# A change to a kernel

A Trainium2 kernel in raw Bass. Each change is traced through the code before it is run; then its result is given, and at the end why.

## The inputs

From the reference program:

~~~python
kernel_name = 'mk_flamingo_gated_d2_seqx_r8_51db41'
~~~

The reference program's inputs, by name, type and shape:

~~~text
x: float32 [4, 256, 256]
ctx_1024: float32 [4, 256, 128]
g_xattn: float32 [2]
g_ffn: float32 [2]
L0_xattn_in_proj_w: float32 [256, 128]
L0_xattn_conv_w: float32 [256, 4]
L0_xattn_conv_b: float32 [256]
L0_xattn_x_proj_w: float32 [40, 256]
L0_xattn_dt_proj_w: float32 [256, 8]
L0_xattn_dt_proj_b: float32 [256]
L0_xattn_A_log: float32 [256, 16]
L0_xattn_D: float32 [256]
L0_ffn_sw1: float32 [2, 256, 176]
L0_ffn_sb1: float32 [2, 176]
L0_ffn_sw2: float32 [2, 176, 256]
L0_ffn_sb2: float32 [2, 256]
L0_ffn_rw1: float32 [32, 256, 176]
L0_ffn_rb1: float32 [32, 176]
L0_ffn_rw2: float32 [32, 176, 256]
L0_ffn_rb2: float32 [32, 256]
L0_ffn_router_w: float32 [256, 32]
L0_ffn_router_b: float32 [32]
L1_xattn_Wq: float32 [128, 128]
L1_xattn_bq: float32 [128]
L1_xattn_Wk: float32 [128, 128]
L1_xattn_bk: float32 [128]
L1_ffn_Wr: float32 [16, 256]
L1_ffn_bias: float32 [16]
L1_ffn_Wg: float32 [16, 256, 128]
L1_ffn_Wu: float32 [16, 256, 128]
L1_ffn_Wd: float32 [16, 128, 256]
L1_ffn_sWg: float32 [256, 128]
L1_ffn_sWu: float32 [256, 128]
L1_ffn_sWd: float32 [128, 256]
~~~

## The kernel

This version passes the check below. Parts that the changes do not touch are left out, as marked.

~~~python
from contextlib import ExitStack
import concourse.bass as bass
from concourse import mybir
from concourse.alu_op_type import AluOpType as ALU
F32 = mybir.dt.float32
BF16 = mybir.dt.bfloat16
F16 = mybir.dt.float16
I32 = mybir.dt.int32
U32 = mybir.dt.uint32
ACT = mybir.ActivationFunctionType
AX = mybir.AxisListType
P = 128
EPS_LN = 1e-5
class MambaSemaphores:
    def __init__(self, new):
# ... lines 16 to 30 left out
        self.wcv_made = new("wcv_made")
# ... lines 32 to 43 left out
        self.th_made = new("th_made")
        self.u_made = new("u_made")
# ... lines 46 to 48 left out
        self.parts_made = new("parts_made")
# ... lines 50 to 52 left out
        self.exp_made = new("exp_made")
        self.ln_made = new("ln_made")
        self.w_made_1 = new("w_made_1")
        self.low_made = new("low_made")
        self.low_added = new("low_added")
        self.delta_made = new("delta_made")
# ... lines 59 to 68 left out
        self.inflow_made = new("inflow_made")
        self.scanned = new("scanned")
# ... lines 71 to 186 left out
def flamingo_two_layer_kernel(nc, io, out):
    B, L, DM = io["x"].shape
    DC = io["ctx_1024"].shape[2]
    DI = io["L0_xattn_in_proj_w"].shape[0]
    TAPS = io["L0_xattn_conv_w"].shape[1]
    DR = io["L0_xattn_dt_proj_w"].shape[1]
    DS = io["L0_xattn_A_log"].shape[1]
# ... lines 194 to 197 left out
    T = B * L
    NT = T // P
    HH = H0 // 2
    TILES0 = (T * K0 + E0 * (P - 1)) // P
    TILES1 = (T * K1 + E1 * (P - 1)) // P
    CH = 2 * L
    NB = DS * 2
# ... lines 205 to 207 left out
    MAIN, MID, LATE = 18, 5, 7
# ... lines 209 to 213 left out
    with ExitStack() as stack:
# ... lines 215 to 218 left out
        bank = stack.enter_context(nc.psum_tensor("bank", [P, 8, 512], F32))
# ... lines 220 to 224 left out
        eye3 = sb("eye3", [P, NB], BF16)
        before = sb("before", [P, P], BF16)
# ... lines 227 to 271 left out
        ln_v = sb("ln_v", [P, 4, CH], on=r1a)
# ... lines 273 to 295 left out
        exp_v = sb("exp_v", [P, 4, CH], on=r2)
        th = sb("th", [P, 2, CH], on=r2)
        ln_late = sb("ln_late", [P, 2, CH], on=r2)
# ... lines 299 to 305 left out
        cu = sb("cu", [P, 2, T], on=r3)
        delta = sb("delta", [P, 2, T], on=r3)
        du = sb("du", [P, 2, T], on=r3)
        sz = sb("sz", [P, NT, DM], on=r3)
        bcp = sb("bcp", [P, T], BF16, on=r3)
        cw = sb("cw", [P, 2, TAPS], on=r3)
        cb = sb("cb", [P, 2], on=r3)
        hcb = sb("hcb", [P, 2], on=r3)
# ... lines 314 to 322 left out
        wcv = sb("wcv", [P, 2, TAPS, DC], on=r3a)
        wip = sb("wip", [P, 2, DC], on=r3a)
        wcT = sb("wcT", [P, TAPS, 2, P], on=r3a)
        xpw = sb("xpw", [DR + NB, DI], on=r3a)
# ... lines 327 to 335 left out
        part = sb("part", [P, CH], on=r3)
# ... lines 337 to 409 left out
        def cols(p):
            return slice(p * CH, (p + 1) * CH)
# ... lines 412 to 443 left out
        def choice_slots(ly, k):
# ... lines 445 to 447 left out
            late = [xg_late[:, n, 0:DM] for n in range(LATE)]
            if ly.i == 0:
                return {2: late + extra[1:], 3: main[0:NT], 4: main[NT:2 * NT],
                        5: main[2 * NT:] + middle + extra[:1]}[k]
            return (main[NT:2 * NT], main[2 * NT:] + middle + extra[:1])[k]
        def slots_freed(ly, k):
            size = RINGS[ly.i]
            last = {n: max(t for t in range(ly.tiles) if t % size == n) for n in range(min(size, ly.tiles))}
            middle, late = range(MAIN, MAIN + MID), range(MAIN + MID, MAIN + MID + LATE)
            if ly.i == 0:
                used = {2: [*late], 3: range(NT), 4: range(NT, 2 * NT), 5: [*range(2 * NT, MAIN), *middle]}[k]
# ... lines 459 to 500 left out
        CONV_BANK = (5, 6, 7, 0)
# ... lines 502 to 520 left out
        def _(sp):
            for dst, src in (
                (wip[:], io["L0_xattn_in_proj_w"].rearrange("(h p) d -> p h d", p=P)),
                (cw[:], io["L0_xattn_conv_w"].rearrange("(h p) k -> p h k", p=P)),
# ... lines 525 to 546 left out
            def load_w1(q):
                e = slice(q * quarter, (q + 1) * quarter)
                sp.dma_start(w1[:, e].rearrange("p e k h -> p (e k) h"),
                             io["L0_ffn_rw1"][e].rearrange("e (k p) h -> p (e k) h", p=P)).then_inc(s.w1_in, 16)
            def load_w2(q):
                e = slice(q * quarter, (q + 1) * quarter)
# ... lines 553 to 594 left out
            for ly in layers:
# ... lines 596 to 619 left out
                if ly.i == 0:
# ... lines 621 to 624 left out
                    for e in (slice(0, E1 // 2), slice(E1 // 2, E1)):
# ... lines 626 to 635 left out
        def _(pool):
# ... lines 637 to 648 left out
            const(pool.memset(bcp[0:NB], 0.0))
            for q in range(1, 4):
                const(pool.affine_select(out=eye3[:], in_=eye3[:], compare_op=ALU.not_equal, fill=1.0, base=-NB * q,
                                         pattern=[[-1, NB]], channel_multiplier=1))
            const(pool.memset(ones16[:], 1.0))
            const(pool.affine_select(out=before[:], in_=ones16[:], compare_op=ALU.is_gt, fill=0.0, base=0,
                                     pattern=[[1, P]], channel_multiplier=-1))
            const(pool.iota(iota_i[:], pattern=[[1, P]], base=0, channel_multiplier=0))
            const(pool.tensor_copy(iota_f[:], iota_i[:]))
            const(pool.tensor_copy(iota_h[:], iota_i[:]))
            const(pool.tensor_scalar(drop[:], ident[:], float(-ROW_TOP), None, ALU.mult))
            const(pool.iota(count_i[:], pattern=[[P, 1 + NT]], base=0, channel_multiplier=1))
            const(pool.tensor_copy(tokid[:], count_i[:]))
            const(pool.tensor_scalar(minus_tok[:], tokid[:, 1:], -1.0, None, ALU.mult))
            const(pool.memset(shTA[64:HH + 1], 1.0))
            assert made[0] == N_CONSTS
            pool.wait_ge(s.var_made, 1)
            pool.tensor_tensor(rstd[:], vareps[:], minus_half[:], ALU.pow).then_inc(s.rstd_made, 1)
            def low_part(q):
                pool.wait_ge(s.w_made_1, q + 1)
# ... lines 669 to 688 stand in the diff
                low_part(q)
            def step(p, t, slot):
                for h in range(2):
                    if h == 0:
                        pool.wait_ge(s.b_copied, t + 1)
                    if t >= 2:
                        pool.wait_ge(s.scanned, 2 * (t - 2) + h + 1)
                    if t in (0, DS):
                        pool.wait_ge(s.du_made, 2 * p + h + 1)
                    pool.tensor_tensor(inflow[:, slot, h], du[:, h, cols(p)], b_sb[:, slot],
                                       ALU.mult).then_inc(s.inflow_made, 1)
            for p in range(2):
                if p == 0:
                    for i in range(DS):
                        step(p, i, i % 2)
                        late_softplus(i)
                else:
                    for i in range(DS):
                        if i == 6:
                            pool.wait_ge(norm.early_var, 1)
                            pool.tensor_tensor(rstd[:, 0:NT // 2], vareps[:, 0:NT // 2], minus_half[:, 0:NT // 2],
                                               ALU.pow).then_inc(norm.std_found, NT // 2)
                        step(p, DS + i, i % 2)
            pool.wait_ge(s.x1_made, 4)
            pool.memset(shT_late[64:HH + 1], 1.0).then_inc(a.shT_ones, 1)
            for ly in layers:
# ... lines 715 to 743 left out
                for k in range(ly.K):
                    for j in range(NT):
# ... lines 746 to 748 left out
                        if k < ly.direct:
# ... lines 750 to 754 left out
                            pool.indirect_dma_start(xs[:, j, :], None, ly.y_rows, rows,
                                                    compute_op=ALU.add).then_inc(lp.acc_in[j], 16)
# ... lines 757 to 763 left out
                                                    ).then_inc(lp.gathered[t % R], 16)
        @block.scalar
        def _(act):
            act.wait_ge(s.consts, 4)
            act.activation(std[:, 0:1], minus_half[:, 0:1], ACT.Tanh)
            act.wait_ge(s.wcT_psum, 2)
            act.wait_ge(s.wcT_made, 1)
            act.copy(flat(wcT, CH, CH), bank[:, 3]).then_inc(s.wcT_made, 1)
            for i in range(2):
                act.wait_ge(s.ctxT_psum, i + 1)
                act.copy(ctxT[:, 2 * i:2 * i + 2, TAPS - 1:],
                         bank[:, i].rearrange("p (b l) -> p b l", b=2)).then_inc(s.ctxT_made, 1)
            act.wait_ge(s.gates_in, 32)
            act.activation(gates[:], gates_raw[:], ACT.Tanh).then_inc(s.gates_made, 1)
            act.wait_ge(s.mamba_in, 96)
            act.activation(a_exp[:], a_log[:], ACT.Exp).then_inc(s.a_made, 1)
            act.wait_ge(s.a_made, 1)
            act.mul(a_neg[:], a_exp[:], -1.0).then_inc(s.a_made, 1)
            act.wait_ge(s.hcb_made, 1)
            def tanh_u(q):
                h = q % 2
# ... lines 785 to 795 stand in the diff
            def projected(p):
                act.wait_ge(s.xp_psum, p + 1)
                act.copy(dtl[:], bank[0:DR, XP_BANK[p]]).then_inc(s.dtl_made, 1)
                if p >= 1:
                    act.wait_ge(s.parts_made, 3 * p)
                act.copy(part16[:], bank[:, XP_BANK[p]]).then_inc(s.hi_made, 1)
                act.copy(bcp[NB:2 * NB, cols(p)], bank[NB:2 * NB, XP_BANK[p]]).then_inc(s.hi_made, 1)
            def falling_exp(q):
                h = q % 2
                act.wait_ge(s.dpre_psum, q + 1)
                act.activation(exp_v[:, q], bank[:, DT_BANK[q]], ACT.Abs, bias=dtb[:, h:h + 1]).then_inc(s.abs_made, 1)
                act.wait_ge(s.abs_made, q + 1)
                act.activation(exp_v[:, q], exp_v[:, q], ACT.Exp, scale=-1.0).then_inc(s.exp_made, 1)
            def rising_part(q):
                h = q % 2
                act.activation(delta[:, h, cols(q // 2)], bank[:, DT_BANK[q]], ACT.Relu,
# ... lines 812 to 818 stand in the diff
            tanh_z(1)
            tanh_z(2)
            projected(0)
            tanh_z(3)
            falling_exp(0)
            falling_exp(1)
            rising_part(0)
            rising_part(1)
# ... lines 827 to 838 stand in the diff
                    if t >= 1:
                        act.wait_ge(s.scanned, 2 * (t - 1) + h + 1)
                    act.activation(decay_of(h)[:, :, 1:],
                                   delta[:, h, cols(p)].rearrange("p (b l) -> p b l", b=2)[:, :, 1:],
                                   ACT.Exp, scale=a_of[:, h, bass.ds(m, 1), slot]).then_inc(s.decay_made, 1)
            act.wait_ge(s.region_free, 1)
            act.wait_ge(s.a_made, 2)
            def shared_hidden(n):
                em, c = n % 4, n // 4
                act.wait_ge(layers[0].s.sh_psum, n + 1)
                if c:
                    act.wait_ge(a.shT_ones, 1)
                act.activation((shTA, shT_late)[c][0:HH, em], bank[0:HH, HIDDEN_BANK[n]], ACT.Relu,
                               bias=sb1[:, em // 2, em % 2:em % 2 + 1]).then_inc(layers[0].s.sh_made, 1)
            for i in range(DS):
                step(0, i, i // 2, i % 2)
                if i == 0:
                    tanh_u(2)
# ... lines 857 to 869 stand in the diff
                if 9 <= i <= 11:
                    for c in ((0, 1), (2,), (3,))[i - 9]:
                        act.wait_ge(a.qk_psum, c + 1)
                        act.activation((qT, kT)[c // 2][:, cols(c % 2)], bank[:, (0, 7)[c % 2]], ACT.Identity,
                                       bias=bqk[:, c // 2:c // 2 + 1]).then_inc(a.qk_made, 1)
                if 12 <= i <= 14:
                    act.wait_ge(s.low_made, 4)
                    for b in ((0, 1), (2,), (3,))[i - 12]:
                        act.wait_ge(a.e_psum, b + 1)
                        act.copy(flat(att, 2 * L, b * 2 * L), bank[:, (0, 7)[b % 2]]).then_inc(a.e_copied, 1)
            for i in range(DS):
                step(1, DS + i, i // 2, i % 2)
                if i in (7, 8):
                    act.wait_ge(norm.early_var, 2)
                    for j in (2 * (i - 7), 2 * (i - 7) + 1):
                        act.activation(xnA[:, j, :], xs[:, j, :], ACT.Identity, bias=shift0[:, j:j + 1],
                                       scale=rstd[:, j:j + 1]).then_inc(norm.normed, 1)
                if i == 9:
                    for half in range(2):
                        act.wait_ge(norm.turned_psum, 2 * half + 2)
                        act.copy(xnTA[:, :, half * 2 * P:(half + 1) * 2 * P].rearrange("p k (j t) -> p j k t", j=2),
                                 bank[:, 5 + half].rearrange("p (j k t) -> p j k t", j=2, k=2)).then_inc(norm.turned, 2)
                if i == 11:
                    act.wait_ge(s.b1_psum, 1)
                    act.copy(b1T[:], bank[0:HH, 5, 2 * P:2 * P + 2 * E0].rearrange("p (k e) -> p k e", k=2)
# ... lines 895 to 897 left out
            def deviation(n):
                j = norm_order[n - 1][1]
                act.wait_ge(norm.var_found, n)
                act.activation(std[:, j:j + 1], meanvar[:, j, 1:2], ACT.Sqrt, bias=eps[:]).then_inc(norm.std_found, 1)
            def turned(n):
                j = n - 1
                act.wait_ge(norm.turned_psum, n)
                act.copy(xnT[:, :, j * P:(j + 1) * P],
                         bank[:, LATE_TURN_BANK[n], 0:DM].rearrange("p (k t) -> p k t", k=2)
                         ).then_inc(norm.turned, 1)
            def shared_tanh(c):
                act.wait_ge(layers[1].s.sh_psum, 2 * c + 1)
                act.activation(sh_tanh[:, cols(c)], bank[:, 3], ACT.Tanh, scale=0.5).then_inc(a.sh_gated, 1)
            def act_choice(ly, n):
                ls, (j, k) = ly.s, by_act[ly.i][n]
                slot = map_slot(ly, j, k)
                if n >= ACT_SLOTS:
                    act.wait_ge(ls.map_used, map_number(ly, *by_act[ly.i][n - ACT_SLOTS]))
                act.activation(slot_hot[:, slot, :], iota_f[:], ACT.Abs, bias=ly.slot_f[:, j, k:k + 1],
                               scale=-1.0).then_inc(a.act_hot_made, 1)
                act.wait_ge(a.act_hot_made, act_hots(ly, n) + 1)
                act.activation(slot_hot[:, slot, :], slot_hot[:, slot, :], ACT.Relu, bias=tokid[:, j + 1:j + 2],
                               scale=minus_tok[:, j:j + 1]).then_inc(a.act_hot_made, 1)
            for ly in layers:
                ls = ly.s
                if ly.i == 1:
                    for i in range(STAGE):
                        j1, j2 = i - 1, i - 2
                        if j2 >= 0:
                            act.wait_ge(norm.shifted, j2 + 1)
                            act.activation(xn[:, j2, :], xs[:, j2, :], ACT.Identity, bias=shift1[:, j2:j2 + 1],
                                           scale=rstd[:, j2:j2 + 1]).then_inc(norm.normed, 1)
                        if i < NT:
# ... lines 931 to 933 left out
                            act.copy(flat(xgT, 2 * P, i % 2 * 2 * P), bank[:, 1 + i % 2, 0:2 * P]).then_inc(a.raw_made, 1)
                            deviation(norm_count("attention", i))
                        if j2 >= 0:
                            act.wait_ge(norm.turned_psum, NT + j2 + 1)
                            act.copy(xnT[:, :, j2 * P:(j2 + 1) * P],
# ... lines 939 to 967 left out
                def transpose_out(t):
# ... lines 969 to 971 left out
                    act.copy(flat(xgT, 2 * P, (t % 2) * 2 * P), bank[:, t % 2, 0:2 * P]).then_inc(lp.xgT_made, 1)
                def hidden_out(t):
# ... lines 974 to 977 left out
                    if ly.i == 0:
                        for k in range(2):
                            act.activation(hidT[0:HH, t % 2, k], bank[0:HH, 4 + t % 2, k * P:(k + 1) * P], ACT.Relu,
                                           bias=b1T[0:HH, k, bass.ds(e, 1)]).then_inc(lp.hidT_made, 1)
                        n = softmax_turned(t)
                        if n is not None:
                            act.copy(attT[:, n // 2, :, n % 2 * P:(n % 2 + 1) * P],
                                     bank[:, 4 + t % 2, 2 * P:4 * P].rearrange("p (k r) -> p k r", k=2)
                                     ).then_inc(a.attT_made, 1)
                    else:
                        act.copy(hidT[:, t % 2, 0], bank[:, 4 + t % 2, 0:P]).then_inc(lp.hidT_made, 2)
# ... lines 989 to 992 left out
                def softmax_part(t):
                    n, at = divmod(t - SOFT_AT, SOFT_STEP)
                    if at == 1 and 0 <= n < 2 * B:
                        act.wait_ge(a.neg_made, n + 1)
                        act.activation(att[:, n, :], att[:, n, :], ACT.Exp, bias=att_neg[:, n:n + 1],
                                       accum_out=att_sum[:, n:n + 1]).then_inc(a.aexp_made, 1)
                transpose_out(0)
                for t in range(ly.tiles):
# ... lines 1001 to 1004 left out
                    if ly.i == 1:
# ... lines 1006 to 1008 left out
                        act.activation(gate_th[:, t % 2], bank[:, 2 + t % 2, 0:H1], ACT.Tanh,
                                       scale=0.5).then_inc(lp.gate_made, 1)
# ... lines 1011 to 1016 left out
        def _(pe):
            pe.wait_ge(s.consts, 2)
            for k in range(TAPS):
                for h in range(2):
                    c = (k % 2) * 2 + h
                    pe.wait_ge(s.wcv_made, 2 * k + h + 1)
                    mm = pe.transpose(bank[:, 2 + k // 2, c * P:(c + 1) * P], wcv[:, h, k, :], ident[:])
# ... lines 1024 to 1030 left out
            def conv(q, taps):
                p, h = q // 2, q % 2
                for k in taps:
                    mm = pe.matmul(bank[:, CONV_BANK[q]], wcT[:, k, h, :], ctxT[:, 2 * p:2 * p + 2, k:k + L],
# ... lines 1035 to 1037 left out
            def projections(p):
                pe.wait_ge(s.u_made, 2 * p + 2)
                for h in range(2):
                    mm = pe.matmul(bank[:, XP_BANK[p]], wxT[:, h, :], cu[:, h, cols(p)], start=h == 0, stop=h == 1)
# ... lines 1042 to 1051 left out
            for h in range(2):
                pe.transpose(bank[:, 4, h * (DR + NB):(h + 1) * (DR + NB)], xpw[:, h * P:(h + 1) * P],
                             ident[0:DR + NB, 0:DR + NB])
# ... lines 1055 to 1067 left out
            def broadcast_b(p, t, m, slot):
                if not (isinstance(t, int) and t < 1):
                    pe.wait_ge(s.b_copied, t)
                pe.matmul(bank[:, 1], pick[:, bass.ds(m, 1), slot].to_broadcast([P, P]), bcp[:, cols(p)],
                          start=True, stop=True).then_inc(s.b_bcast, 1)
            def broadcast_c(p, t, m, slot):
                if not (isinstance(t, int) and t < 1):
                    pe.wait_ge(s.prod_made, 2 * t)
                pe.matmul(bank[:, 3], pick[:, bass.ds(m + DS // 2, 1), slot].to_broadcast([P, P]), bcp[:, cols(p)],
                          start=True, stop=True).then_inc(s.c_bcast, 1)
            def ysum(p, t, slot, stop=False):
                for h in range(2):
                    pe.wait_ge(s.prod_made, 2 * t + h + 1)
                    pe.matmul(bank[:, Y_BANK[p][h]], ident[:], prod[:, slot, h], start=False,
                              stop=stop).then_inc(s.y_summed, 1)
            def start_y(p):
                for h in range(2):
                    pe.matmul(bank[:, Y_BANK[p][h]], dg[:, h, :], cu[:, h, cols(p)], start=True, stop=False)
# ... lines 1086 to 1094 left out
            pe.wait_ge(s.parts_made, 3)
# ... lines 1096 to 1112 left out
                    mm.then_inc(a.wqkT_psum, 1)
                if 8 <= i <= 10:
                    pe.wait_ge(a.wqkT_made, 2)
                    for c in ((0, 1), (2,), (3,))[i - 8]:
                        if c >= 2:
                            pe.wait_ge(a.qk_made, c - 1)
                        p = c % 2
                        pe.matmul(bank[:, (0, 7)[c % 2]], wqkT[:, c // 2, :], ctxT[:, 2 * p:2 * p + 2, TAPS - 1:],
                                  start=True, stop=True).then_inc(a.qk_psum, 1)
                if 11 <= i <= 13:
                    pe.wait_ge(a.qk_made, 4)
                    for b in ((0, 1), (2,), (3,))[i - 11]:
                        if b >= 2:
                            pe.wait_ge(a.e_copied, b - 1)
                        for n in (2 * b, 2 * b + 1):
                            mm = pe.matmul(bank[:, (0, 7)[b % 2], n % 2 * L:(n % 2 + 1) * L], qT[:, n * P:(n + 1) * P],
                                           kT[:, b * L:(b + 1) * L], start=True, stop=True)
                        mm.then_inc(a.e_psum, 1)
            def late_channels(i):
                if i == 1:
# ... lines 1133 to 1141 stand in the diff
                j = n - 1
                for k in range(2):
                    mm = pe.transpose(bank[:, 5 + j // 2, (j % 2 * 2 + k) * P:(j % 2 * 2 + k + 1) * P],
                                      xnA[:, j, k * P:(k + 1) * P], ident[:])
                mm.then_inc(norm.turned_psum, 1)
            def early_logits():
                pe.wait_ge(norm.turned, NT // 2)
                for j in range(NT // 2):
                    for k in range(2):
                        mm = pe.matmul(bank[:, LOGIT_BANKS[0][0], j * E0:(j + 1) * E0], xnTA[:, k, j * P:(j + 1) * P],
                                       router0[:, k, :], start=k == 0, stop=k == 1)
                mm.then_inc(layers[0].s.logits_psum, 1)
            def hidden_half(n, k):
                ls = layers[0].s
                em, c = n % 4, n // 4
                if k == 0 and n >= 1 and HIDDEN_BANK[n] == HIDDEN_BANK[n - 1]:
                    pe.wait_ge(ls.sh_made, n)
                elif k == 0 and n >= 2 and HIDDEN_BANK[n] == HIDDEN_BANK[n - 2]:
                    pe.wait_ge(ls.sh_made, n - 1)
                mm = pe.matmul(bank[0:HH, HIDDEN_BANK[n]], sw1[:, em // 2 * 2 + k, em % 2 * HH:(em % 2 + 1) * HH],
                               xnTA[:, k, :] if c == 0 else xnT[:, k, cols(1)], start=k == 0, stop=k == 1)
                if k == 1:
                    mm.then_inc(ls.sh_psum, 1)
            for i in range(DS - 2):
                broadcast_b(0, i + 2, (i + 2) // 2, i % 2)
                late_channels(i)
                attention_matrices(i)
# ... lines 1169 to 1174 stand in the diff
            broadcast_b(1, DS + 1, 0, 1)
            ysum(0, DS - 1, 1, stop=True)
            pe.wait_ge(a.e_copied, B)
            start_y(1)
            for i in range(DS):
                if i + 2 < DS:
                    broadcast_b(1, DS + i + 2, (i + 2) // 2, i % 2)
                if i + 1 < DS:
                    broadcast_c(1, DS + i + 1, (i + 1) // 2, 1 - i % 2)
                ysum(1, DS + i, i % 2, stop=i == DS - 1)
                if i == 1:
                    gated_back(0)
                if i == 7:
                    pe.wait_ge(s.l0_in, 112)
                    for n in range(1, NT // 2 + 1):
                        early_turn(n)
                if i == 9:
                    early_logits()
                    for k in range(2):
                        mm = pe.transpose(bank[0:HH, 5, 2 * P + k * E0:2 * P + (k + 1) * E0],
# ... lines 1195 to 1228 left out
            def shared_gate_up(c, g, k):
                if c and k == 0 and g == 0:
                    pe.wait_ge(a.sh_half, 2)
                mm = pe.matmul(bank[:, 3 + g], (swg, swu)[g][:, k, :], xnT[:, k, cols(c)], start=k == 0, stop=k == 1)
                if k == 1:
                    mm.then_inc(layers[1].s.sh_psum, 1)
            def shared_out(ly, j):
                dst = bank[:, BASE_BANK[ly.i][j // 2], j % 2 * DM:(j % 2 + 1) * DM]
                if ly.i == 0:
# ... lines 1238 to 1241 left out
                    tok = slice(j % 4 * P, (j % 4 + 1) * P)
# ... lines 1243 to 1402 left out
                pe.wait_ge(route.last_made, 2 * ly.i + 2)
                owners = {0: expert(PE, ly, 0)}
                for t in range(ly.tiles + 2):
                    if t + 1 < ly.tiles:
                        rows_in(t + 1)
                    if t < ly.tiles:
                        up(t, owners[t])
                    if t + 1 < ly.tiles:
                        owners[t + 1] = expert(PE, ly, t + 1)
                    if 1 <= t <= ly.tiles:
                        hidden_in(t - 1)
                    if t >= 2:
                        down(t - 2, owners.pop(t - 2))
        @block.vector
        def _(dve):
            def link(ins):
                ins.then_inc(s.dve_step, 1)
                steps[0] += 1
                dve.wait_ge(s.dve_step, steps[0])
            steps = [0]
# ... lines 1423 to 1430 stand in the diff
            dve.wait_ge(s.mamba_in, 96)
            dve.tensor_scalar(hcb[:], cb[:], 0.5, None, ALU.mult).then_inc(s.hcb_made, 1)
            dve.wait_ge(s.x_in, 16)
            for j in range(NT):
                ins = dve.bn_stats(stats[:, j, :], xs[:, j, :])
            link(ins)
            for j in range(NT):
                ins = dve.bn_aggr(meanvar[:, j, :], stats[:, j, :])
            link(ins)
            dve.tensor_scalar(vareps[:], meanvar[:, :, 1], EPS_LN, None, ALU.add).then_inc(s.var_made, 1)
            dve.wait_ge(s.xw_psum, 1)
            xw = bank[:, 4, 0:2 * (DR + NB)].rearrange("p (h c) -> p h c", h=2)
            for r in range(1, 4):
                dve.tensor_copy(wxT[:, :, r * NB:(r + 1) * NB], xw[:, :, DR:]).then_inc(s.xw_made, 1)
            dve.tensor_copy(wxT[:, :, 0:DR], xw[:, :, 0:DR]).then_inc(s.xw_made, 1)
            dve.tensor_copy(dtpT[:], bank[0:DR, 4, P:3 * P].rearrange("p (h c) -> p h c", h=2)).then_inc(s.xw_made, 1)
            dve.wait_ge(s.wcT_made, 1)
            dve.wait_ge(s.xw_made, 6)
            for h in range(2):
                ins = dve.memset(decay_of(h)[:, :, 0:1], 0.0)
            ins.then_inc(s.region_free, 1)
            dve.wait_ge(s.consts, 2)
            for h in range(2):
                dve.tensor_scalar(dg[:, h, :], ident[:], dsk[:, h:h + 1], None, ALU.mult).then_inc(s.dg_made, 1)
            dve.wait_ge(s.gates_made, 1)
            link(dve.tensor_scalar(hg[:], gates[:, 0:1], 0.5, None, ALU.mult))
            dve.tensor_scalar(g_mean[:], gates[:, 1:2], 1.0 / L, None, ALU.mult)
            for g in range(2):
                dve.tensor_scalar(hg_moe[:, g:g + 1], gates[:, 2 + g:3 + g], 0.5, None, ALU.mult)
# ... lines 1460 to 1472 stand in the diff
                for j in tiles:
                    dve.tensor_scalar(sz[:, j, :], xs[:, j, :], meanvar[:, j, 0:1], rstd[:, j:j + 1],
                                      ALU.subtract, ALU.mult).then_inc(s.z_normed, 1)
            def silu_z(i):
                dve.wait_ge(s.z_th, i + 1)
                dve.scalar_tensor_tensor(flat(sz, CH, i * CH), ln_v[:, i], 1.0, flat(sz, CH, i * CH),
                                         ALU.add, ALU.mult).then_inc(s.z_made, 1)
            def split_parts(p):
                dve.wait_ge(s.hi_made, 2 * p + 2)
# ... lines 1482 to 1487 stand in the diff
                dve.tensor_tensor(bcp[third, cols(p)], part[third], bcp[third, cols(p)],
# ... lines 1489 to 1496 stand in the diff
            norm_z(range(NT))
            silu_z(0)
            silu_z(1)
            split_parts(0)
            high_part(0)
            silu_z(2)
            high_part(1)
            silu_z(3)
            for h in range(2):
                d = delta[:, h, cols(0)]
                dve.wait_ge(s.low_made, h + 1)
                dve.wait_ge(s.relu_made, h + 1)
                dve.tensor_tensor(d, d, th[:, h], ALU.add).then_inc(s.low_added, 1)
                dve.wait_ge(s.ln_made, h + 1)
                dve.wait_ge(s.low_added, h + 1)
                dve.tensor_tensor(d, d, ln_v[:, h], ALU.add).then_inc(s.delta_made, 1)
                dve.wait_ge(s.delta_made, h + 1)
                dve.tensor_tensor(du[:, h, cols(0)], d, cu[:, h, cols(0)], ALU.mult).then_inc(s.du_made, 1)
            def step(p, t, slot):
                for h in range(2):
                    dve.wait_ge(s.decay_made, 2 * t + h + 1)
                    dve.wait_ge(s.inflow_made, 2 * t + h + 1)
                    if not (isinstance(t, int) and t < 1):
                        dve.wait_ge(s.prod_made, 2 * (t - 1) + h + 1)
                    dve.tensor_tensor_scan(state[:, h], bank[:, DECAY_BANK[h]],
                                           inflow[:, slot, h], 0.0, ALU.mult, ALU.add).then_inc(s.scanned, 1)
                for h in range(2):
                    if h == 0:
                        dve.wait_ge(s.c_bcast, t + 1)
                    dve.wait_ge(s.scanned, 2 * t + h + 1)
                    if not (isinstance(t, int) and t < 2):
                        dve.wait_ge(s.y_summed, 2 * (t - 2) + h + 1)
                    dve.tensor_tensor(prod[:, slot, h], state[:, h], bank[:, 3],
                                      ALU.mult).then_inc(s.prod_made, 1)
# ... lines 1531 to 1542 left out
            def norm_out(j, rstd_made):
                dve.wait_ge(s.dve_step, rstd_made)
                dve.tensor_scalar(xn[:, j, :], xs[:, j, :], meanvar[:, j, 0:1], rstd[:, j:j + 1],
                                  ALU.subtract, ALU.mult).then_inc(norm.normed, 1)
# ... lines 1547 to 1557 left out
            def mix(p, b):
                j = 4 * p + 2 * b
                dve.wait_ge(s.mix_psum, 2 * p + b + 1)
                dve.scalar_tensor_tensor(flat(xs, CH, j * DM), bank[:, Y_BANK[p][b]], hg[:, 0:1],
                                         flat(xs, CH, j * DM), ALU.mult, ALU.add).then_inc(s.x1_made, 1)
            def take_logits(ly, j0, n, b):
                dve.tensor_tensor(ly.logits[:, j0:j0 + n, 0:ly.E],
                                  bank[:, b, 0:n * ly.E].rearrange("p (j e) -> p j e", e=ly.E),
                                  (rbias0, rbias1)[ly.i][:].unsqueeze(1).to_broadcast([P, n, ly.E]),
                                  ALU.add).then_inc(norm.taken, 1)
# ... lines 1568 to 1570 left out
            def find_top(ly, j0, n):
                for j in range(j0, j0 + n):
                    ins = dve.max(top[:, j, :], ly.logits[:, j, 0:ly.E])
                link(ins)
                link(dve.memset(top[:, j0:j0 + n, ly.K:], LOWEST))
            def choose(ly, j0, n):
                for j in range(j0, j0 + n):
                    ins = dve.match_replace(ly.cut[:, j, :], top[:, j, :], ly.logits[:, j, :], MARK)
                link(ins)
                dve.tensor_tensor(ly.chosen.rearrange("p (j e) -> p j e", e=ly.E)[:, j0:j0 + n],
                                  ly.cut[:, j0:j0 + n, 0:ly.E], ly.logits[:, j0:j0 + n, 0:ly.E],
                                  ALU.not_equal).then_inc(ly.s.chosen_made, 1)
            def add_base(ly, j):
                dve.wait_ge(ly.s.base_psum, j // 2 * 2 + 2)
                dve.scalar_tensor_tensor(xs[:, j, :], bank[:, BASE_BANK[ly.i][j // 2], j % 2 * DM:(j % 2 + 1) * DM],
                                         hg_moe[:, ly.i:ly.i + 1], xs[:, j, :], ALU.mult, ALU.add
                                         ).then_inc(ly.s.based, 1)
            for i in range(DS):
                step(0, i, i % 2)
                if i == 0:
                    silu_u(2)
# ... lines 1592 to 1599 stand in the diff
                if i == 1:
                    gate(0)
                if i == 2:
                    for b in range(2):
                        mix(0, b)
                if i == 3:
                    dve.wait_ge(s.x1_made, 2)
                    early_stats = [norm_stats(j) for j in early]
                if i == 4:
                    for j, m in zip(early, early_stats):
                        norm_var(j, m)
                    dve.wait_ge(norm.var_found, NT // 2)
                    dve.tensor_scalar(vareps[:, 0:NT // 2], meanvar[:, 0:NT // 2, 1], EPS_LN, None,
                                      ALU.add).then_inc(norm.early_var, 1)
                if i == 5:
                    early_shift()
            ly0, late = layers[0], NT // 2
            dve.memset(ly0.logits[:, :, E0:], LOWEST)
            dve.wait_ge(ly0.s.logits_psum, 1)
            dve.wait_ge(s.l0_in, 112)
            take_logits(ly0, 0, late, LOGIT_BANKS[0][0])
            find_top(ly0, 0, late)
            gate(1)
            choose(ly0, 0, late)
# ... lines 1624 to 1641 left out
            def add_choices(ly, k, j0, j1, added):
# ... lines 1643 to 1650 left out
                if j1 - j0 == 1:
                    dve.tensor_tensor(xs[:, j0, :], xs[:, j0, :], slots[j0], ALU.add).then_inc(lp.added, 1)
                else:
                    first = NT if ly.i else (k - 3) * NT
                    at = xg_late[:, :, 0:DM] if first < 0 else xg[:, first:first + NT, 0:DM]
                    dve.tensor_tensor(xs[:, j0:j1, :], xs[:, j0:j1, :], at, ALU.add).then_inc(lp.added, 1)
            def stage_step(i):
# ... lines 1658 to 1672 left out
                if 0 <= j1 < NT:
                    dve.wait_ge(s.dve_step, j1_rstd)
                    dve.wait_ge(a.att_psum, j1 + 1)
                    dve.scalar_tensor_tensor(xs[:, j1, :], bank[:, 5 + j1 % 2, 0:L], rstd[:, j1:j1 + 1], xs[:, j1, :],
                                             ALU.mult, ALU.add).then_inc(a.x3_made, 1)
# ... lines 1678 to 1680 left out
            def shared_half(c):
                dve.wait_ge(a.sh_gated, c + 1)
                dve.scalar_tensor_tensor(sh_gate[:, cols(c)], sh_tanh[:, cols(c)], 1.0, bank[:, 3],
                                         ALU.add, ALU.mult).then_inc(a.sh_half, 1)
                dve.wait_ge(a.sh_half, 2 * c + 1)
                dve.wait_ge(layers[1].s.sh_psum, 2 * c + 2)
                dve.tensor_tensor(shT1[:, cols(c)], sh_gate[:, cols(c)], bank[:, 4], ALU.mult).then_inc(a.sh_half, 1)
            def softmax_part(t):
# ... lines 1689 to 1695 left out
                if at == 2:
                    dve.wait_ge(a.aexp_made, n + 1)
                    link(dve.reciprocal(att_rec[:, n:n + 1], att_sum[:, n:n + 1]))
                    link(dve.tensor_scalar(att_rec[:, n:n + 1], att_rec[:, n:n + 1], gates[:, 1:2], None, ALU.mult))
                    dve.tensor_scalar(att[:, n, :], att[:, n, :], att_rec[:, n:n + 1], g_mean[:],
                                      ALU.mult, ALU.subtract).then_inc(a.att_made, 1)
            for ly in layers:
# ... lines 1703 to 1712 left out
                if ly.i == 0:
                    dve.wait_ge(ls.logits_psum, 2)
                    take_logits(ly, late, late, LOGIT_BANKS[0][1])
                    find_top(ly, late, late)
                    choose(ly, late, late)
# ... lines 1718 to 1723 left out
                dve.tensor_tensor(ly.above, ly.logits[:, :, 0:E], top[:, :, 0:1].to_broadcast([P, NT, E]),
                                  ALU.subtract).then_inc(ls.shifted, 1)
# ... lines 1726 to 1730 left out
                link(dve.tensor_scalar(ntiles[:, 0:E], count, 1.0 / P, (P - 1) / (2 * P), ALU.mult, ALU.add))
                link(dve.tensor_scalar(ntiles[:, 0:E], ntiles[:, 0:E], WHOLE, -WHOLE, ALU.add, ALU.add))
                dve.tensor_scalar(row0[:, 0:E], ntiles[:, 0:E], float(P), None, ALU.mult)
                link(dve.tensor_tensor_scan(tile_end[:, 0:E], ntiles[:, 0:E], ntiles[:, 0:E], 0.0, ALU.add, ALU.max))
                link(dve.scalar_tensor_tensor(row0[:, 0:E], tile_end[:, 0:E], float(-P), row0[:, 0:E],
                                              ALU.mult, ALU.add))
                link(dve.tensor_tensor(ly.key, row0[:, 0:E].unsqueeze(1).to_broadcast([P, NT, E]),
                                       rank.rearrange("p (j e) -> p j e", e=E), ALU.subtract))
                for j in range(NT):
                    ins = dve.max(top[:, j, :], ly.key[:, j, :])
                link(ins)
                rows = flat(row_i, NT * K)
                link(dve.tensor_scalar(ly.row_i, top[:, :, 0:K], -1.0, float(ROW_TOP), ALU.mult, ALU.add))
                dve.tensor_scalar(ly.tile_i, rows, P.bit_length() - 1, None, ALU.logical_shift_right)
                link(dve.tensor_scalar(ly.slot_i, rows, P - 1, None, ALU.bitwise_and))
                dve.tensor_copy(flat(tile_h, NT * K), ly.tile_i)
                link(dve.tensor_copy(flat(slot_f, NT * K), ly.slot_i))
                for j in range(NT):
                    if j == 4:
                        dve.wait_ge(route.weights_masked, ly.i + 1)
                        if ly.i == 1:
                            dve.tensor_reduce(wall[:], ly.above, AX.X, ALU.add)
                        link(dve.tensor_reduce(wsum[:], ly.logits[:, :, 0:E], AX.X, ALU.add))
                        if ly.i == 1:
                            link(dve.scalar_tensor_tensor(wsum[:], wall[:], 1e-9, wsum[:], ALU.mult, ALU.add))
                        link(dve.reciprocal(wrec[:], wsum[:]))
# ... lines 1757 to 1770 left out
                    if j == 0:
                        link(dve.tensor_scalar(ended[:, 0:E], tile_end[:, 0:E], tokid[:, 0:1], None, ALU.is_le))
                        link(dve.tensor_reduce(owner[:], ended[:, 0:E], AX.X, ALU.add))
# ... lines 1774 to 1788 left out
                link(dve.tensor_scalar(last_i[:], bank[0:1, 1, 2 * P:2 * P + NT * 8], -1.0,
                                       float(ROW_TOP + P * (ly.done + 1)), ALU.mult, ALU.add))
# ... lines 1791 to 1802 left out
                for t in range(ly.tiles):
# ... lines 1804 to 1813 left out
                    else:
                        dve.wait_ge(lp.gate_made, t + 1)
                        dve.scalar_tensor_tensor(hid[:, v, 0:H1], gate_th[:, v], 1.0, bank[:, 2 + v, 0:H1],
                                                 ALU.add, ALU.mult).then_inc(lp.half_made, 1)
# ... lines 1818 to 1844 left out
~~~

## The check

Each version is built for the chip and then run in the instruction-level simulator with its race detector on. The run must end, and the outputs must be finite and agree with the reference within bounds. A version can fail by a data race, a semaphore race, a deadlock, NaN or inf, wrong values, a read of memory that it has not written, or a refusal by the build. The simulator fills memory that was never written with NaN and refuses most reads of bytes that still belong to an earlier tile.

## Change 1, to the kernel above

~~~diff
--- before.py
+++ after.py
@@ -669,20 +669,29 @@
                 pool.tensor_tensor(th[:, q % 2], exp_v[:, q], th[:, q % 2], ALU.subtract).then_inc(s.low_made, 1)
             def late_softplus(i):
                 late = lambda t, q: t[:, q % 2, cols(1)]
-                if i in (6, 7):
-                    low_part(i - 4)
-                if i in (8, 9):
-                    q = i - 6
+                if i == 3:
+                    pool.wait_ge(s.parts_made, 5)
+                    pool.wait_ge(s.inflow_made, 2 * i + 2)
+                    third = slice(3 * NB, P)
+                    pool.tensor_tensor(bcp[third, cols(1)], part[third], bcp[third, cols(1)],
+                                       ALU.subtract).then_inc(s.parts_made, 1)
+                    pool.wait_ge(s.parts_made, 6)
+                if i in (5, 7):
+                    q = 2 + (i - 5) // 2
+                    pool.wait_ge(s.w_made_1, 2 * q)
+                    pool.tensor_tensor(exp_v[:, q], exp_v[:, q], ln_late[:, q % 2], ALU.add).then_inc(s.low_made, 1)
+                if i in (6, 8):
+                    q = 2 + (i - 6) // 2
                     pool.wait_ge(s.relu_made, q + 1)
                     pool.wait_ge(s.low_made, q + 1)
-                    pool.tensor_tensor(late(delta, q), late(delta, q), th[:, q % 2], ALU.add).then_inc(s.low_added, 1)
-                if i in (10, 11):
-                    q = i - 8
+                    pool.tensor_tensor(late(delta, q), late(delta, q), exp_v[:, q], ALU.add).then_inc(s.low_added, 1)
+                if i in (9, 10):
+                    q = i - 7
                     pool.wait_ge(s.ln_made, q + 1)
                     pool.wait_ge(s.low_added, q + 1)
-                    pool.tensor_tensor(late(delta, q), late(delta, q), ln_late[:, q % 2], ALU.add).then_inc(s.delta_made, 1)
-                if i in (12, 13):
-                    q = i - 10
+                    pool.tensor_tensor(late(delta, q), late(delta, q), th[:, q % 2], ALU.add).then_inc(s.delta_made, 1)
+                if i in (11, 13):
+                    q = 2 + (i - 11) // 2
                     pool.wait_ge(s.delta_made, q + 1)
                     pool.tensor_tensor(late(du, q), late(delta, q), late(cu, q), ALU.mult).then_inc(s.du_made, 1)
             for q in range(2):
@@ -785,11 +794,10 @@
                 act.wait_ge(s.conv_psum, q + 1)
                 if q >= 2:
                     act.wait_ge(s.low_added, q - 1)
-                act.activation(th[:, h], bank[:, CONV_BANK[q]], ACT.Tanh, bias=hcb[:, h:h + 1],
-                               scale=0.5).then_inc(s.th_made, 1)
-                if q >= 2:
-                    act.activation(cu[:, h, cols(1)], bank[:, CONV_BANK[q]], ACT.Identity, bias=hcb[:, h:h + 1],
-                                   scale=0.5).then_inc(s.th_made, 1)
+                act.activation(th[:, h], bank[:, CONV_BANK[q]], ACT.Tanh, bias=hcb[:, h:h + 1]
+                               ).then_inc(s.th_made, 1)
+                act.wait_ge(s.th_made, 2 * q + 1)
+                act.activation(th[:, h], th[:, h], ACT.Identity, bias=1.0).then_inc(s.th_made, 1)
             def tanh_z(i):
                 act.wait_ge(s.z_normed, 2 * i + 2)
                 act.activation(ln_v[:, i], flat(sz, CH, i * CH), ACT.Tanh, scale=0.5).then_inc(s.z_th, 1)
@@ -812,7 +820,19 @@
                                bias=dtb[:, h:h + 1]).then_inc(s.relu_made, 1)
             def log_of(q):
                 act.wait_ge(s.exp_made, q + 1)
-                act.activation((ln_v, ln_late)[q // 2][:, q % 2], exp_v[:, q], ACT.Ln, bias=1.0).then_inc(s.ln_made, 1)
+                act.activation(ln_v[:, q], exp_v[:, q], ACT.Ln, bias=1.0).then_inc(s.ln_made, 1)
+            def middle_part():
+                act.wait_ge(s.parts_made, 4)
+                act.copy(bcp[2 * NB:P, cols(1)], part[2 * NB:P]).then_inc(s.parts_made, 1)
+            def one_plus(q):
+                act.wait_ge(s.u_made, 4)
+                act.wait_ge(s.exp_made, q + 1)
+                act.activation(th[:, q % 2], exp_v[:, q], ACT.Identity, bias=1.0).then_inc(s.w_made_1, 1)
+                act.wait_ge(s.w_made_1, 2 * q - 1)
+                act.activation(ln_late[:, q % 2], th[:, q % 2], ACT.Identity, bias=1.0, scale=-1.0).then_inc(s.w_made_1, 1)
+            def log_of_sum(q):
+                act.wait_ge(s.w_made_1, 2 * q)
+                act.activation(th[:, q % 2], th[:, q % 2], ACT.Ln).then_inc(s.ln_made, 1)
             tanh_u(0)
             tanh_u(1)
             tanh_z(0)
@@ -827,12 +847,16 @@
             act.wait_ge(s.z_made, 2)
             log_of(0)
             log_of(1)
+            LOGS_AT = 7
             a_of = a_neg[:].rearrange("p h (m i) -> p h m i", i=2)
-            def step(p, t, m, slot):
+            def b_copy(t, slot):
                 act.wait_ge(s.b_bcast, t + 1)
-                if not (isinstance(t, int) and t < 2):
+                if t >= 2:
                     act.wait_ge(s.inflow_made, 2 * (t - 1))
                 act.copy(b_sb[:, slot], bank[:, 1]).then_inc(s.b_copied, 1)
+            def step(p, t, m, slot):
+                if t != LOGS_AT + 1:
+                    b_copy(t, slot)
                 for h in range(2):
                     if t in (0, DS):
                         act.wait_ge(s.delta_made, 2 * p + h + 1)
@@ -857,13 +881,22 @@
                     tanh_u(3)
                 if i == 2:
                     projected(1)
-                if i in (4, 5):
-                    falling_exp(i - 2)
-                    rising_part(i - 2)
+                if i == 3:
+                    middle_part()
+                    falling_exp(2)
+                if i == 4:
+                    rising_part(2)
+                    one_plus(2)
+                if i == 5:
+                    falling_exp(3)
                 if i == 6:
-                    log_of(2)
-                    log_of(3)
-                if i == 7:
+                    rising_part(3)
+                    one_plus(3)
+                if i == LOGS_AT:
+                    b_copy(i + 1, (i + 1) % 2)
+                    log_of_sum(2)
+                    log_of_sum(3)
+                if i == 8:
                     act.wait_ge(a.wqkT_psum, 1)
                     act.copy(flat(wqkT, 2 * P), bank[:, 7, 0:2 * P]).then_inc(a.wqkT_made, 1)
                     act.copy(flat(router1, 2 * E1), bank[:, 7, 2 * P:2 * P + 2 * E1]).then_inc(a.wqkT_made, 1)
@@ -1133,9 +1166,9 @@
                     projections(1)
                 if i == 2:
                     delta_in(2)
-                if i == 4:
+                if i == 3:
                     pe.wait_ge(s.hi_made, 4)
-                    pe.wait_ge(s.parts_made, 6)
+                    pe.wait_ge(s.parts_made, 4)
                     delta_in(3)
             def early_turn(n):
                 pe.wait_ge(norm.normed, n)
@@ -1169,6 +1202,7 @@
                 broadcast_c(0, i + 1, (i + 1) // 2, 1 - i % 2)
                 ysum(0, i, i % 2)
             broadcast_c(0, DS - 1, DS // 2 - 1, 1)
+            pe.wait_ge(s.parts_made, 6)
             broadcast_b(1, DS, 0, 0)
             ysum(0, DS - 2, 0)
             broadcast_c(1, DS, 0, 0)
@@ -1423,8 +1457,8 @@
             dve.wait_ge(s.w_in, 32)
             for k in range(TAPS):
                 for h in range(2):
-                    dve.tensor_scalar(wcv[:, h, k, :], wip[:, h, :], cw[:, h, k:k + 1], None,
-                                      ALU.mult).then_inc(s.wcv_made, 1)
+                    dve.tensor_scalar(wcv[:, h, k, :], wip[:, h, :], cw[:, h, k:k + 1], 0.5,
+                                      ALU.mult, ALU.mult).then_inc(s.wcv_made, 1)
             dve.memset(wxT[:, :, DR:NB], 0.0).then_inc(s.xw_made, 1)
             dve.wait_ge(s.wcT_psum, 1)
             dve.tensor_copy(flat(wcT, CH), bank[:, 2]).then_inc(s.wcT_made, 1)
@@ -1460,13 +1494,8 @@
             dve.wait_ge(s.hcb_made, 1)
             def silu_u(q):
                 p, h = q // 2, q % 2
-                if p == 0:
-                    dve.wait_ge(s.th_made, q + 1)
-                    link(dve.tensor_scalar(cu[:, h, cols(p)], bank[:, CONV_BANK[q]], 0.5, hcb[:, h:h + 1],
-                                           ALU.mult, ALU.add))
-                else:
-                    dve.wait_ge(s.th_made, 2 * q)
-                dve.scalar_tensor_tensor(cu[:, h, cols(p)], th[:, h], 1.0, cu[:, h, cols(p)],
+                dve.wait_ge(s.th_made, 2 * q + 2)
+                dve.scalar_tensor_tensor(cu[:, h, cols(p)], bank[:, CONV_BANK[q]], hcb[:, h:h + 1], th[:, h],
                                          ALU.add, ALU.mult).then_inc(s.u_made, 1)
             def norm_z(tiles):
                 dve.wait_ge(s.rstd_made, 1)
@@ -1482,6 +1511,8 @@
                 ps = bank[:, XP_BANK[p]]
                 low, third = slice(2 * NB, P), slice(3 * NB, P)
                 dve.tensor_tensor(part[low], ps[low], part16[low], ALU.subtract).then_inc(s.parts_made, 1)
+                if p == 1:
+                    return
                 dve.wait_ge(s.parts_made, 3 * p + 1)
                 dve.tensor_copy(bcp[low, cols(p)], part[low]).then_inc(s.parts_made, 1)
                 dve.wait_ge(s.parts_made, 3 * p + 2)
@@ -1489,8 +1520,6 @@
                                   ALU.subtract).then_inc(s.parts_made, 1)
             def high_part(q):
                 dve.wait_ge(s.exp_made, q + 1)
-                if q >= 2:
-                    dve.wait_ge(s.u_made, q + 1)
                 dve.tensor_scalar(th[:, q % 2], exp_v[:, q], 1.0, -1.0, ALU.add, ALU.add).then_inc(s.w_made_1, 1)
             silu_u(0)
             silu_u(1)
@@ -1592,8 +1621,6 @@
                     silu_u(3)
                 if i == 2:
                     split_parts(1)
-                if i in (4, 5):
-                    high_part(i - 2)
             early = range(NT // 2)
             for i in range(DS):
                 step(1, DS + i, i % 2)
~~~

### Trace

1. The diff, hunk by hunk.
- Pool `late_softplus`: i=3 now finishes `bcp[96:128, cols(1)]` (`parts_made`). The chain for q=2,3 moves to i=5..13 and uses `exp_v`, `ln_late`, `th`, `delta`, `du`.
- ACT `tanh_u`: tanh without scale, then `th += 1` in place; two `th_made` each; no `cu` write.
- ACT helpers: `middle_part`, `one_plus`, `log_of_sum`; `log_of` only for q=0,1.
- ACT `step`: `b_copy` split out, with t=8 copied early.
- ACT loop: new places at i=3..8; the `wqkT` copy moves from 7 to 8.
- PE: `delta_in(3)` at i=3 after `parts_made` 4; `parts_made` 6 moved before `broadcast_b(1, DS, 0, 0)`.
- DVE: `wcv` times 0.5; `silu_u` in one instruction; `split_parts(1)` returns early; `high_part(2)` and `high_part(3)` removed.

2. Arithmetic of the convolution. `wcv` is halved exactly, so the conv bank holds half the convolution, and `hcb` is `cb*0.5`. With x the biased convolution, bank+hcb = x/2. ACT gives tanh(x/2)+1, and `scalar_tensor_tensor(cu, bank, hcb, th, ALU.add, ALU.mult)` gives (x/2)(1+tanh(x/2)), which is silu(x). One PSUM tensor input and one SBUF input are legal for VectorE. The pointer scalar plus the immediate 0.5 in `wcv` is also legal: the immediate is fp32 and the pointer scalar is a [P,1] operand.

3. `th_made` and `th`. For q=0 the tanh gives 1, the wait is `2*q + 1` = 1, and the add gives 2; DVE waits `2*q + 2` = 2. For q=2 the values are 5, 5, 6, 6; for q=3 they are 7, 7, 8, 8. The overwrite of `th[:, 0]` at q=2 waits `low_added` 1, after DVE's last read. Does DVE now hold the conv bank too long? `silu_u(3)` reads bank 0 and `silu_u(2)` bank 7; PE's `projections(1)` waits `u_made` 4 at i=1, so PE work issued after it is behind both reads. PE lines 1096 to 1112 are left out; no hazard shows in the print.

4. Removed `link` in `silu_u`. The intermediate `cu` value is gone, so the RAW it guarded is gone. `steps` is counted while the code is traced, so remaining waits stay consistent. Pool reads `cu` cols(1) at i=11: it earlier waited `w_made_1` 4, which ACT raised after `u_made` 4. That is ordered.

5. Softplus, q=2. `falling_exp(2)` at i=3 gives e in `exp_v[:,2]`, with `exp_made` 3. `one_plus(2)` waits `u_made` 4 and `exp_made` 3, writes w=1+e to `th[:,0]`, then waits `2 * q - 1` = 3. DVE's two `high_part` increments come before `u_made` 4, so 3 is exactly ACT's first one. `ln_late[:,0]` = 1-w then raises it to 4. Pool at i=5 waits 4 and forms e+(1-w), the rounding remainder. For q=3 the values are 5, wait 5, 6, and Pool waits 6. `log_of_sum` waits 4 and 6 and puts ln(w) in `th`. Pool adds the remainder and then ln(w) to the relu part. This is the same sum as `low_part` with `log_of`.

6. Counts in Pool. i=5: `low_made` 3. i=6: waits `relu_made` 3 and `low_made` 3, `low_added` 3. i=7: `low_made` 4. i=8: waits 4 and 4, `low_added` 4. i=9 and 10: `ln_made` 3, 4 and `low_added` 3, 4, then `delta_made` 3, 4. i=11 and 13: `q = 2 + (i - 11) // 2` gives 2 and 3, then `du_made` 3, 4. Step t=16 waits `du_made` 3 and 4, so all are met on the same queue beforehand.

7. Does the in-place Ln of `th` clash with a reader? After `one_plus`, the only reader of w is the `ln_late` activation, complete at 2q, and `log_of_sum` waits 2q. Pool's in-place `exp_v` write also waits 2q, after ACT's read of e. Closed.

8. `exp_v` now lives past `low_made` 4: Pool reads `exp_v[:,3]` at i=8. ACT waits `low_made` 4 before writing `att` at i=12. The layout of `att` is left out; suppose it overlaps `exp_v`, or `th`, which Pool reads until i=10. ACT's `step(0, 12, ...)` waits `scanned` 23; that scan waits `inflow_made` 23, from Pool's step 11. Pool issues step 11 after late i=10, where `pool.wait_ge(s.low_added, q + 1)` needs 4. The `exp_v` reads are therefore ordered explicitly. For `th[:,1]`, the read at i=10 precedes step 11's first half on each Q7 core, and completion of step 11 needs all eight cores; the Trainium skill's GPSIMD page describes each core taking its own share in turn, finishing before it starts the next. Closed.

9. Parts. `split_parts(0)` gives 3; `split_parts(1)` gives 4 at DVE i=2. ACT waits 4 at i=3, copies partitions 64..127, and gives 5. Pool waits 5, subtracts on 96..127, and gives 6. Three engines increment, but in one chain. bf16 residues and operand kinds match those of p=0. PE `delta_in(3)` needs only the XP bank read out: ACT by `hi_made` 4, DVE by `parts_made` 4. PE's first printed read of `bcp[:, cols(1)]` is `broadcast_b(1, DS, 0, 0)`, now behind `parts_made` 6. The earlier `broadcast_b(0, ...)` read cols(0). Closed.

10. Early `b_copy(8, 0)` at ACT i=7. It waits `b_bcast` 9 and `inflow_made` 14, which is Pool steps 0..6, so slot 0's reader of t=6 is finished. PE issues that broadcast at i=6 after `b_copied` 8, raised by t=7. `step` skips t=8 only, so `b_copied` becomes 9 once and t=9 follows. No double copy.

11. Deadlock. ACT i=3 waits DVE i=2 (`parts_made` 4) and PE i=2 (`dpre_psum` 3); PE i=2 first waits `b_copied` 4, already issued by ACT's t=3. DVE i=2 waits `hi_made` 4 from ACT i=2. Pool i=3 waits ACT i=3. ACT i=5 waits PE i=3, behind `b_copied` 5 from t=4. Pool i=7 waits ACT i=6; Pool i=9 waits ACT i=7, whose `inflow_made` 14 needs only Pool step 6. PE i=8 waits `wqkT_made` from ACT i=8; ACT's early `b_copy` at i=7 needs `b_bcast` 9 (PE i=6), and step 8 needs `scanned` of t=7, whose scan needs `prod_made` of t=6 and `c_bcast` 7 (PE i=5). No cycle.

12. Semaphore overlap: `ln_made`, `relu_made` and `exp_made` have one incrementing engine; `low_added`, `delta_made` and `du_made` pass from DVE to Pool after DVE's share. Pool's third `low_added` follows `w_made_1` 4, hence `u_made` 4, hence DVE's first two. No mixed count.

13. Regions. `ln_late` is first written at i=4 instead of i=6, and `th` and `exp_v` live a little longer. The tenancy of `r2` and the DMA waits are in omitted lines, so that risk is not settled; nothing printed shows a conflict. No buffer grows.

14. Weighing: arithmetic, counts and order all close. The riskiest new access is Pool's later read of `exp_v` and `th` before `att`, closed by ACT's `act.wait_ge(s.scanned, 2 * (t - 1) + h + 1)` through step 11. The forecast is a pass, with a residual risk of a data race in an unseen overlay.

Verdict before the run: it passes the check (chance of passing: 77 in 100).

### Result

The version passed the check. It also gave the right result on a Trainium2 chip.

## Why change 1 passed

A near version failed with a data race:

~~~text
RaceCondition: Serialization hazard (Pool instruction with Q7 core 6 reading SBUF partitions 96-111 then Pool instruction with Q7 core 0 reading SBUF partitions 96-111): the earlier instruction is Pool instruction #36 and engine Pool is only synchronized with Pool instructions through #34 when the current instruction issues; two Q7 cores both reading, or both writing, the same 16 SBUF partitions at the same time can corrupt data and hang the Pool engine (seen on trn2 hardware). Make the Pool engine wait for the earlier instruction's completion before it issues the current one.
Earlier instruction:
[cut]
~~~

From that version to this one:

~~~diff
--- before.py
+++ after.py
@@ -672,7 +672,9 @@
                 if i == 3:
                     pool.wait_ge(s.parts_made, 5)
+                    pool.wait_ge(s.inflow_made, 2 * i + 2)
                     third = slice(3 * NB, P)
                     pool.tensor_tensor(bcp[third, cols(1)], part[third], bcp[third, cols(1)],
                                        ALU.subtract).then_inc(s.parts_made, 1)
+                    pool.wait_ge(s.parts_made, 6)
                 if i in (5, 7):
                     q = 2 + (i - 5) // 2
~~~

The place that could most easily have broken is the new Pool instruction at i=3, `pool.tensor_tensor(bcp[third, cols(1)], part[third], bcp[third, cols(1)], ALU.subtract)`. Its operands start at partition 96 (`third = slice(3 * NB, P)`, given the four NB-wide groups of `bcp`). The message supplies the deciding rule. In a Pool compute instruction the Q7 cores are counted from the operand's start partition, so core 0 serves partitions 96-111 here, while core 6 serves them in a full 128-partition instruction.

Just before it, `step(p, i, i % 2)` issues two full-height `inflow` multiplies. `pool.wait_ge(s.inflow_made, 2 * i + 2)` waits for 8, the count after step 3, so both have finished. After it, `pool.wait_ge(s.parts_made, 6)` holds step 4 until the subtract is done; 6 is its own increment.

The near version lacks both lines. Its message names core 6 reading 96-111 and then core 0 reading 96-111, with Pool synchronized only through #34 while #36 is the earlier one. That fits a step 3 multiply followed by the subtract, likely, since the instruction text is cut. The wait on 8 removes that pair. The opposite pair, subtract then step 4, is covered by the second wait; no run shows it failing alone (not run).

The trace in hindsight. The forecast was right, but the trace missed the deciding risk: step 9 checked `parts_made` 4, 5, 6 as a data chain and never asked which Q7 cores serve partitions 96-111. Both new waits went unexamined.

Step 8's per-core order of the `th` read before step 11 does hold, since each core finishes its own share before it starts the next and completion of step 11 needs all eight cores.

Steps 3, 8 and 13 rested on left-out lines: the PE code, the place of `att`, and the tenancy of `r2`. The pass settles for the simulator that no such overlap raced, and the chip run gave the right result.

To carry over. When a change adds a Pool compute instruction whose operands start at another partition than its Pool neighbours', check for a completion wait before it and after it, even where no data is shared.
